# A change to a kernel

A Trainium2 kernel in raw Bass for eight cores. Each change is traced through the code before it is run; then its result is given, and at the end why.

## The inputs

From the reference program:

~~~python
kernel_name = 'mk_seq_preln_d1_jaxref_1024_a17713'
def setup_inputs(seed: int = 0):
    np.random.seed(seed)
    _w = jnp.asarray
    def _L0_attn_setup():
        import jax, jax.numpy as jnp
        import numpy as np
        import math
        N_HEADS = 16
        def _rope_tables(seq_len, head_dim):
            pos = jnp.arange(seq_len, dtype=jnp.float32)
            freqs = jnp.exp(jnp.arange(0, head_dim, 2, dtype=jnp.float32) * (-math.log(10000.0) / head_dim))
            angles = pos[:, None] * freqs[None, :]
            cos_emb = jnp.zeros((seq_len, head_dim), jnp.float32).at[:, 0::2].set(jnp.cos(angles))
            sin_emb = jnp.zeros((seq_len, head_dim), jnp.float32).at[:, 1::2].set(jnp.sin(angles))
            return (cos_emb, sin_emb)
        key = jax.random.key(seed)
        ks = jax.random.split(key, 5)
        B, S, D = (2, 2048, 1024)
        scale = 1.0 / math.sqrt(D)
        return {'x': jax.random.normal(ks[0], (B, S, D), jnp.float32), 'Wq': jax.random.normal(ks[1], (D, D), jnp.float32) * scale, 'Wk': jax.random.normal(ks[2], (D, D), jnp.float32) * scale, 'Wv': jax.random.normal(ks[3], (D, D), jnp.float32) * scale, 'Wo': jax.random.normal(ks[4], (D, D), jnp.float32) * scale}
    _L0_attn_in = _L0_attn_setup()
    def _L0_ffn_setup():
        import jax, jax.numpy as jnp
        import numpy as np
        EPS = 1e-05
        def rmsnorm(x):
            return x * jax.lax.rsqrt(jnp.mean(x * x, axis=-1, keepdims=True) + EPS)
        def act_quant(x):
            scale = 127.0 / jnp.clip(jnp.max(jnp.abs(x), axis=-1, keepdims=True), 1e-05)
            q = jnp.clip(jnp.round(x * scale), -128.0, 127.0) / scale
            return x + jax.lax.stop_gradient(q - x)
        def weight_quant(w):
            scale = 1.0 / jnp.clip(jnp.mean(jnp.abs(w)), 1e-05)
            q = jnp.clip(jnp.round(w * scale), -1.0, 1.0) / scale
            return w + jax.lax.stop_gradient(q - w)
        def bitlinear(x, w, b):
            xq = act_quant(rmsnorm(x))
            wq = weight_quant(w)
            return jnp.einsum('bsd,fd->bsf', xq, wq) + b
        key = jax.random.key(seed)
        k0, k1, k2 = jax.random.split(key, 3)
        B, S, D, F = (2, 8192, 1024, 4096)
        x = jax.random.normal(k0, (B, S, D), dtype=jnp.float32)
        w1 = jax.random.normal(k1, (F, D), dtype=jnp.float32) * (1.0 / np.sqrt(D))
        b1 = jnp.zeros((F,), dtype=jnp.float32)
        w2 = jax.random.normal(k2, (D, F), dtype=jnp.float32) * (1.0 / np.sqrt(F))
        b2 = jnp.zeros((D,), dtype=jnp.float32)
        return {'x': x, 'w1': w1, 'b1': b1, 'w2': w2, 'b2': b2}
    _L0_ffn_in = _L0_ffn_setup()
    _d = {
        "L0_attn_x": _L0_attn_in["x"],
        "L0_attn_Wq": _L0_attn_in["Wq"],
        "L0_attn_Wk": _L0_attn_in["Wk"],
        "L0_attn_Wv": _L0_attn_in["Wv"],
        "L0_attn_Wo": _L0_attn_in["Wo"],
        "L0_ffn_w1": _L0_ffn_in["w1"],
        "L0_ffn_b1": _L0_ffn_in["b1"],
        "L0_ffn_w2": _L0_ffn_in["w2"],
        "L0_ffn_b2": _L0_ffn_in["b2"],
    }
    _x0 = _d["L0_attn_x"]
    _d["L0_attn_x"] = jax.random.normal(jax.random.fold_in(jax.random.key(seed), 1), (4, 4096, 1024), dtype=_x0.dtype)
    del _x0
    return _d
~~~

## The kernel

This version passes the check below. Parts that the changes do not touch are left out, as marked.

~~~python
import math
from contextlib import ExitStack
import numpy as np
import concourse.bass as bass
import concourse.mybir as mybir
from concourse.bass_utils import run_bass_kernel_spmd
F32 = mybir.dt.float32
BF16 = mybir.dt.bfloat16
F16 = mybir.dt.float16
F8 = mybir.dt.float8e4
AF = mybir.ActivationFunctionType
ALU = mybir.AluOpType
AX = mybir.AxisListType.X
B, S, D, FF = 4, 4096, 1024, 4096
TQ = S // 2
NDC = D // 128
NP = 8
NTB = S // 512
NQB = TQ // 512
NKT = S // 128
NBLK = NQB * NP
NIT = NBLK * NKT
NTT = TQ // 128
EPS = 1e-5
RND = 1536.0
SCALE = 0.125
NE = 6
NKC = 9
# ... lines 29 to 39 stand in the diff
        self.slot = {}
# ... lines 41 to 51 stand in the diff
        self.slot[(kind, t, i)] = len(self.slot)
        if self.step < NSTEP:
            for _ in range(n):
                if self.free > 0:
                    self.free -= 1
                    self.burst[self.step] += 1
                    continue
                while self.credit <= 0:
                    self.step += 1
                    self.credit += self.share(self.step)
                if self.step >= NSTEP:
                    return
                self.ops[self.step] += 1
                self.credit -= cost
            self.slot_step[(kind, t, i)] = self.step
# ... lines 67 to 104 stand in the diff
        for t in range(t0 + 1, NTT):
            self.wo(t)
        for t in range(t0, NTT):
            self.rows_in(t, 0, 4)
            if t > t0:
                self.turn(t - 1)
# ... lines 111 to 117 stand in the diff
    nc = bass.Bass("TRN2", target_bir_lowering=False)
    def din(name, shape):
        return nc.dram_tensor(name, shape, F32, kind="ExternalInput").ap()
    x_tm = din("x_tm", [S, D])
    wqE = din("wqE", [D, 512])
    wkE = din("wkE", [D, 512])
    wvT = din("wvT", [D, D])
    woT = din("woT", [D, D])
    w1T = din("w1T", [D, FF])
    w2T = din("w2T", [FF, D])
    b1r = din("b1r", [1, FF])
    b2r = din("b2r", [1, D])
    cosT = din("cosT", [128, S])
    sinT = din("sinT", [128, S])
    eyef = din("eyef", [128, 128])
    hblk = din("hblk", [128, 128])
    y_out = nc.dram_tensor("y", [TQ, D], F32, kind="ExternalOutput").ap()
    kscr = nc.dram_tensor("kscr", [16, 32, 2, S], BF16).ap()
    qscr = nc.dram_tensor("qscr", [16, 32, 2, TQ], BF16).ap()
    vscr = nc.dram_tensor("vscr", [NP, 128, NKT, 128], BF16).ap()
    woscr = nc.dram_tensor("woscr", [D, D], BF16).ap()
    st_all = ExitStack()
    with st_all:
        def mk(stack, name, shape, dtype=F32):
            return stack.enter_context(nc.sbuf_tensor(name, shape, dtype))
        SEMS = [
            "sBAR", "dEYF", "dEYB", "dEYE", "dWk", "dWq", "dWv0", "dWv1", "dCS0",
            "dCS1", "dCS2", "dWOS",
            "dXa0", "dXa1", "dXa2", "dXa3", "dXa4", "dXa5", "dXa6", "dXa7",
            "dA0", "dA1", "dA2", "dA3", "aW1", "vST", "aR", "vZ", "gZ", "pZT", "aZT", "pKQ", "vKR",
            "aKS", "pN", "vN", "pV", "aVE", "dKS0", "dKS1", "dKS2", "dKS3", "dKS4",
# ... lines 149 to 155 stand in the diff
        ]
        SM = {n: st_all.enter_context(nc.semaphore(n)) for n in SEMS}
        eye_f = mk(st_all, "eye_f", [128, 128])
        eye_b = mk(st_all, "eye_b", [128, 128], BF16)
        eye_h = mk(st_all, "eye_h", [128, 128], F16)
        ones_f = mk(st_all, "ones_f", [128, 128])
        ones_b = mk(st_all, "ones_b", [128, 32], BF16)
        negG = mk(st_all, "negG", [128, NP])
        epsv = mk(st_all, "epsv", [128, 1])
        eps2v = mk(st_all, "eps2v", [128, 1])
        tinyv = mk(st_all, "tinyv", [128, 1])
        nrnd = mk(st_all, "nrnd", [128, 1])
        a1m = mk(st_all, "a1m", [128, 1])
        a2m = mk(st_all, "a2m", [128, 1])
        thr1 = mk(st_all, "thr1", [128, 1])
        nthr1 = mk(st_all, "nthr1", [128, 1])
        thr2 = mk(st_all, "thr2", [128, 1])
        nthr2 = mk(st_all, "nthr2", [128, 1])
        a1q = mk(st_all, "a1q", [128, 1])
        a2q = mk(st_all, "a2q", [128, 1])
        PS = st_all.enter_context(nc.psum_tensor("PS", [128, 4096], F32))
        block = st_all.enter_context(nc.Block())
        bar_k = [0]
        def barrier_all():
            k = bar_k[0] + 1
            def mkbar(e):
                e.drain().then_inc(SM["sBAR"], 1)
                e.wait_ge(SM["sBAR"], 5 * k)
# ... lines 184 to 189 left out
        Vp = [mk(st_all, "Vp0", [128, NKT, 128], BF16)]
        h = mk(st_all, "h", [128, FF])
        wst = [h[:, i * 1024:(i + 1) * 1024] for i in range(4)]
        WSEM = [SM[f"dWs{i}"] for i in range(4)]
# ... lines 194 to 225 left out
        KQ = []
        for kind in ("k", "q"):
            for i in range(4):
                KQ.append((0, kind, i))
# ... lines 230 to 250 left out
        def _(e):
            def load_rot(lo, hi, sem):
                e.dma_start(out=cos_s[:, lo:hi], in_=cosT[:, lo:hi]
                            ).then_inc(sem, 16)
                e.dma_start(out=sin_s[:, lo:hi], in_=sinT[:, lo:hi]
                            ).then_inc(sem, 16)
            def store_kq(n):
                tb, kind, i = KQ[n]
                scr = kscr if kind == "k" else qscr
# ... lines 260 to 265 left out
            def store_v(tb, lo, hi, sem):
                e.dma_start(out=vscr[lo:hi, :, 4 * tb:4 * tb + 4, :].rearrange(
                                "m p j d -> p m (j d)"),
                            in_=vst[tb % NVS][:, lo:hi, :, :].rearrange(
# ... lines 270 to 301 left out
            e.dma_start(out=Vp[0][:, NKT - 4:NKT, :],
                        in_=vscr[0, :, NKT - 4:NKT, :]
# ... lines 304 to 308 left out
        def _(e):
            def load_w(src, dst, sem):
                for hf in range(2):
                    e.dma_start(
                        out=dst[:, 4 * hf:4 * hf + 4, :],
                        in_=src[hf * 512:(hf + 1) * 512, :].rearrange(
# ... lines 315 to 326 left out
            for t in range(4, NKT):
# ... lines 328 to 335 left out
            for g in range(4):
                e.dma_start(out=wst[g], in_=w2T[g * 128:(g + 1) * 128, :]
                            ).then_inc(WSEM[g], 16)
# ... lines 339 to 343 left out
            e.dma_start(out=Vp[0][:, 0:NKT - 4, :],
                        in_=vscr[0, :, 0:NKT - 4, :]).then_inc(SM["dP1"], 16)
        @block.vector
        def _(e):
# ... lines 348 to 354 left out
            def stats(t):
                if t >= NKT:
# ... lines 357 to 366 left out
            def rot(n):
                tb, kind, i = KQ[n]
# ... lines 369 to 383 left out
            def normmax(n):
                tb, kind, i = KQ[n]
                dst = knm if kind == "k" else qnm
                e.wait_ge(SM["pN"], n + 1)
                e.reduce_max(dst[:, i, tb:tb + 1], bank(4 + n % 2), axis=AX
# ... lines 389 to 408 left out
            for n in range(8, NKQ):
                tb, kind, i = KQ[n]
                normmax(n - 3)
                rot(n)
                if kind == "k":
# ... lines 414 to 417 left out
            e.reduce_max(kqm[:, 0:4], knm[:], axis=AX)
            e.reduce_max(kqm[:, 4:8], qnm[:], axis=AX)
            e.wait_ge(SM["aW1"], 32)
            e.reduce_sum(w1s1[:], w1sum[:], axis=AX)
            e.drain().then_inc(SM["vG"], 1)
            e.wait_ge(SM["pG"], 1)
            e.reduce_max(g44[:], PS[0:4, 0:256].rearrange(
                "p (a b) -> p a b", b=64), axis=AX)
# ... lines 426 to 441 left out
        def _(e):
            e.wait_ge(SM["vG"], 1)
            def rstd(t):
                if t >= NKT:
# ... lines 446 to 452 left out
            def evac_z(t):
                if t >= NKT:
# ... lines 455 to 478 left out
            def load_x(t):
                if t >= NKT:
# ... lines 481 to 488 left out
            def load_w1(ch):
# ... lines 490 to 493 left out
                e.dma_start(
                    out=wst[ch % 4],
# ... lines 496 to 498 left out
            def w1abs(ch):
                e.wait_ge(ASEM[ch % 4], 16 * (ch // 4 + 1))
                e.activation(wst[ch % 4], wst[ch % 4], AF.Abs,
# ... lines 502 to 522 left out
            for tb in range(1, NTB - 1):
                for i in range(4):
# ... lines 525 to 537 left out
                    for _ in range(2 if (4 * (tb - 1) + i) % 3 == 2 else 1):
# ... lines 539 to 551 left out
        def _(e):
            e.wait_ge(SM["dEYB"], 16)
            def tr_z(t):
                if t >= NKT:
# ... lines 556 to 570 left out
            def proj_kq(n):
                tb, kind, i = KQ[n]
                w = wk_b if kind == "k" else wq_b
                if n in (0, 4):
                    e.wait_ge(SM["dWk" if kind == "k" else "dWq"], 32)
# ... lines 576 to 662 left out
        Vp.append(mk(st_all, "Vp1", [128, NKT, 128], BF16))
        Et = [mk(st_all, f"Et{i}", [128, 1024], BF16) for i in range(NE)]
        q1s = mk(st_all, "q1s", [128, D], F16)
        q1f = mk(st_all, "q1f", [128, NDC, 128], BF16)
        q2s = [mk(st_all, f"q2s{i}", [128, 1024], F16) for i in range(2)]
        q2f = mk(st_all, "q2f", [128, 32, 128], BF16)
        y1 = [mk(st_all, f"y1_{i}", [128, D]) for i in range(NY)]
        ctx = mk(st_all, "ctx", [128, NP, 512], BF16)
        b1b = mk(st_all, "b1b", [128, FF])
        b2b = mk(st_all, "b2b", [128, D])
        Dn = mk(st_all, "Dn", [128, 512])
        Cn = mk(st_all, "Cn", [128, 512])
        Tn = mk(st_all, "Tn", [128, 512])
        wgt = mk(st_all, "wgt", [128, 1024], BF16)
        w2sum = mk(st_all, "w2sum", [128, 32])
        w2s1 = mk(st_all, "w2s1", [128, 1])
        bs2 = mk(st_all, "bs2", [128, 2, 6])
        lnmv = mk(st_all, "lnmv", [128, 4, 2])
        mxn = mk(st_all, "mxn", [128, 4, 2])
        r2 = mk(st_all, "r2", [128, 4])
        s1c = mk(st_all, "s1c", [128, 4])
        k1c = mk(st_all, "k1c", [128, 4])
        c1o = mk(st_all, "c1o", [128, 4])
        tA = mk(st_all, "tA", [128, 4])
        tB = mk(st_all, "tB", [128, 4])
        ss4 = mk(st_all, "ss4", [128, 4])
        hm = mk(st_all, "hm", [128, 2])
        s2a = mk(st_all, "s2a", [128, 1])
        mx1 = mk(st_all, "mx1", [128, 1])
        rr = mk(st_all, "rr", [128, 1])
        am2 = mk(st_all, "am2", [128, 1])
# ... lines 694 to 699 stand in the diff
        def cV(b):
            return bank(6 if b < NP and b % 2 else 4)
        def cD(b):
            return bank(7 if b < NP and b % 2 else 5)
        SLOT = PLAN.slot
        K0 = SLOT[("wo", NTT - 4, 0)]
        TAIL_BANKS = [6 + K0 % 2, 6 + (K0 + 1) % 2, 0, 1, 2, 3, 4, 5]
        TAIL = range(NTT - 4, NTT)
        DONE = {}
        n_act = 0
        for (kind, t, i), k in SLOT.items():
            if kind == "t2" and t in TAIL:
                n_act += 1
                DONE[k] = (SM["aX"], n_act)
            else:
                DONE[k] = (SM["vX"], k + 1 - n_act)
        hk = [Kp[i].ap().bitcast(F32) for i in range(2)]
        qe = [Et[i].ap().bitcast(F16) for i in (4, 5)]
        def spare(t):
            return t in TAIL and t % 2 == 1
        def hs(t, lo, n):
            if spare(t):
                return hk[lo // 2048][:, lo % 2048:lo % 2048 + n]
            return h[:, lo:lo + n]
        def q2row(t, q):
            if t in TAIL and q >= 2:
                return qe[q - 2]
            return q2s[q % 2][:]
        def q2t(t):
            return Vp[0] if spare(t) else q2f
        q1b = q1s.ap().bitcast(BF16)
        q2b = [x.ap().bitcast(BF16) for x in q2s]
        DT2 = [SM["dT2a"], SM["dT2b"]]
        LATE = TAIL[0]
        def xbank(k):
            return bank(6 + k % 2 if k < K0 else TAIL_BANKS[(k - K0) % 8])
        @block.sync
        def _(e):
            def load_kvq(b):
                if b >= 2:
                    e.wait_ge(SM["pSC"], NKT * (b - 1))
                kv_pair(e, b, DK[b % 2])
                if b >= 2:
                    e.wait_ge(SM["pAV"], NKT * (b - 1))
                e.dma_start(out=Vp[b % 2][:], in_=vscr[b % NP]
# ... lines 745 to 751 stand in the diff
                e.dma_start(out=wo_v.rearrange("p (c f) -> p c f", f=1024)
                            [:, 0:NDC, :],
                            in_=woscr.rearrange("(c p) f -> p c f", p=128)
                            ).then_inc(SM["dWO"], 16)
            def flip1(t):
                e.wait_ge(SM["vQ1"], t + 1)
                if t:
                    e.wait_ge(SM["pX"], SLOT[("f1", t - 1, 7)] + 1)
                e.dma_start_transpose(q1f[:], q1b).then_inc(SM["dT1"], 16)
            def flip2(t, q):
                e.wait_ge(SM["vQ2"], 4 * t + q + 1)
                if t and q == 0:
                    e.wait_ge(SM["pX"], SLOT[("f2", t - 1, 1)] + 1)
                e.dma_start_transpose(q2f[:, 8 * q:8 * q + 8, :], q2b[q % 2]
                                      ).then_inc(DT2[q % 2], 16)
            load_kvq(1)
            for p in range(NSTEP):
                b, s = divmod(p, NKT // 2)
                if s == 0 and 1 <= b < NBLK - 1:
                    load_kvq(b + 1)
                    if b == 1:
                        e.dma_start(out=b1b[:], in_=b1r.partition_broadcast(128)
                                    ).then_inc(SM["dB"], 16)
                        e.dma_start(out=b2b[:], in_=b2r.partition_broadcast(128)
                                    ).then_inc(SM["dB"], 16)
                if p == STEPS - 1:
                    load_wo(0)
                if p == PLAN.ln[(p // STEPS - 1, 0)] if p >= STEPS else False:
                    flip1(4 * (p // STEPS - 1))
                for t in range(LATE):
                    if p == PLAN.gelu[t] and t % 4 < 3:
                        flip1(t + 1)
# ... lines 784 to 797 stand in the diff
                if g < 32 or g >= 64:
                    c = g % 32
                    e.dma_start(out=wst[g % 4],
                                in_=w2T[c * 128:(c + 1) * 128, :]
                                ).then_inc(WSEM[g % 4], 16)
                else:
                    c, q = divmod(g - 32, 4)
                    e.dma_start(out=wst[g % 4],
                                in_=w1T[c * 128:(c + 1) * 128,
                                        q * 1024:(q + 1) * 1024]
                                ).then_inc(WSEM[g % 4], 16)
            def load_x(fb):
                for t in range(4 * fb, 4 * fb + 4):
                    if t >= NY:
                        e.wait_ge(YS[t % NY], 16 * (t // NY))
                    e.dma_start(out=y1[t % NY][:],
                                in_=x_tm[t * 128:(t + 1) * 128, :]
                                ).then_inc(YL[t % NY], 16)
            def store_y(t):
                e.wait_ge(SM["vOUT"], t + 1)
# ... lines 818 to 823 stand in the diff
                e.tensor_tensor(y1[t % NY][:], y1[t % NY][:], b2b[:], ALU.add
                                ).then_inc(SM["gB2"], 1)
                if t >= 1:
                    store_y(t - 1)
                if t % 4 == 3 and t + 1 < NTT:
                    load_x(t // 4 + 1)
            store_y(NTT - 1)
            for i in range(NY):
                e.wait_ge(YS[i], 16 * len(range(i, NTT, NY)))
        @block.tensor
        def _(e):
            def score(it):
                b, j = divmod(it, NKT)
                K, Q = Kp[b % 2], Qp[b % 2]
                if it == 0:
                    e.wait_ge(SM["dP0"], 32)
                elif j == 0:
                    e.wait_ge(DK[b % 2], 32 * ((b + 1) // 2))
                if it >= 2:
                    e.wait_ge(SM["aEX"], it - 1)
                e.matmul(Sp[it % 2][:, 0:512], K[0:64, j * 128:(j + 1) * 128],
                         Q[0:64, :], start=True, stop=True,
                         tile_position=(0, 0), skip_group_check=True)
                e.matmul(Sp[it % 2][:, 512:1024],
                         K[64:128, j * 128:(j + 1) * 128], Q[64:128, :],
                         start=True, stop=True, tile_position=(64, 0),
                         skip_group_check=True).then_inc(SM["pSC"], 1)
            def values(it):
                b, j = divmod(it, NKT)
# ... lines 853 to 857 left out
                if j == 0:
                    if b >= 2:
                        e.wait_ge(SM["vEV"], b - 1 if b <= NP else b)
                    if b == 4:
                        e.wait_ge(SM["vW2s"], 2)
                e.wait_ge(SM["aEX"], it + 1)
                if it == NKT - 4:
                    e.wait_ge(SM["dV7"], 16)
                for r in range(4):
                    e.matmul(cV(b)[32 * r:32 * r + 32, :],
                             Vp[b % 2][:, j, 32 * r:32 * r + 32],
                             E[:, 512 * (r // 2):512 * (r // 2) + 512],
                             start=(j == 0), stop=(j == NKT - 1),
                             tile_position=(0, 32 * r), skip_group_check=True)
            def sums(it):
                b, j = divmod(it, NKT)
                for r in range(4):
                    E = Et[(it + r % 2) % NE]
                    mm = e.matmul(cD(b)[32 * r:32 * r + 32, :], ones_b[:],
                                  E[:, 512 * (r // 2):512 * (r // 2) + 512],
                                  start=(j == 0), stop=(j == NKT - 2),
                                  tile_position=(0, 32 * r),
                                  skip_group_check=True)
                    if r >= 2:
                        mm.then_inc(SM["pAV"], 1)
            def wait_slot(k):
                if 2 <= k < K0 + 2:
                    e.wait_ge(*DONE[k - 2])
                if k >= K0 + 8:
                    e.wait_ge(*DONE[k - 8])
            def side():
                for fb in range(NQB):
                    e.wait_ge(SM["vCTX"], NP * (fb + 1))
                    e.wait_ge(SM["dWO"], 16 * (fb + 1))
                    for w in range(4):
                        t = 4 * fb + w
                        yield from heads(t)
                        if t == LATE:
                            yield from turn1(t)
                    if fb == NQB - 1:
                        break
# ... lines 899 to 906 stand in the diff
                        yield from turn2(t - 1)
# ... lines 908 to 914 stand in the diff
                    yield from ffn2(NTT - 1, hf)
            def product(t, out, rows, w, start, stop):
                if t >= LATE:
                    return e.matmul(out, rows, w, start=start, stop=stop,
                                    skip_group_check=True)
                for r in range(4):
                    mm = e.matmul(out[32 * r:32 * r + 32, :],
                                  rows[:, 32 * r:32 * r + 32], w,
                                  start=start, stop=stop,
                                  tile_position=(0, 32 * r),
                                  skip_group_check=True)
                return mm
            def heads(t):
                w = t % 4
                for hf in range(2):
                    k = SLOT[("wo", t, hf)]
                    wait_slot(k)
                    for m in range(NP):
                        mm = product(
                            t, xbank(k), ctx[:, m, w * 128:(w + 1) * 128],
                            wo_v[:, m * 1024 + hf * 512:
                                 m * 1024 + hf * 512 + 512],
                            m == 0, m == NP - 1)
                        if m == NP - 1:
                            mm.then_inc(SM["pX"], 1)
                        yield
            def turn1(t):
# ... lines 942 to 944 left out
                for c in range(NDC):
# ... lines 946 to 950 left out
                    yield
            def ffn1(t, lo, hi):
                if t >= LATE:
# ... lines 954 to 956 left out
                for fc in range(lo, hi):
                    k = SLOT[("f1", t, fc)]
                    wait_slot(k)
                    for c in range(NDC):
# ... lines 961 to 966 left out
                        yield
            def turn2(t):
                for q in range(4):
# ... lines 970 to 972 left out
                    for c in range(8):
# ... lines 974 to 978 left out
                        yield
            def ffn2(t, hf):
                if hf == 0:
                    if t >= LATE:
                        e.wait_ge(*DONE[SLOT[("t2", t, 3)]])
                    else:
                        e.wait_ge(DT2[0], 32 * (t + 1))
                        e.wait_ge(DT2[1], 32 * (t + 1))
                k = SLOT[("f2", t, hf)]
                wait_slot(k)
                for fc in range(32):
                    mm = product(
                        t, xbank(k), q2t(t)[:, fc, :],
                        w2q[:, fc, hf * 512:(hf + 1) * 512],
                        fc == 0, fc == 31)
                    if fc == 31:
                        mm.then_inc(SM["pX"], 1)
                    yield
            units = side()
            score(0)
            for p in range(NSTEP):
                s = p % (NKT // 2)
                if p < STEPS:
# ... lines 1002 to 1006 left out
                if p > STEPS:
                    score(2 * p)
                if p != STEPS:
# ... lines 1010 to 1014 left out
                if p < STEPS:
                    score(2 * p + 2)
                if p == STEPS - 1:
                    score(2 * p + 3)
                for _ in range(PLAN.burst[p] + PLAN.ops[p]):
                    next(units)
                if p == 58:
                    e.wait_ge(SM["vW2s"], 1)
                    e.wait_ge(SM["vEV"], 3)
                    e.matmul(bank(4)[:, 0:1], ones_f[:], w2s1[:], start=True,
                             stop=True, skip_group_check=True
                             ).then_inc(SM["pW2s"], 1)
# ... lines 1027 to 1029 left out
            for _ in units:
                pass
        @block.scalar
        def _(e):
            def ln_chain(fb, part):
                w = slice(1, 4) if part else slice(0, 1)
                e.wait_ge(SM["vLN"], 2 * fb + part + 1)
# ... lines 1037 to 1041 left out
            def gelu(t):
                for hf in range(2):
                    e.wait_ge(*DONE[SLOT[("f1", t, 4 * hf + 3)]])
# ... lines 1045 to 1053 left out
            for it in range(NIT):
                p = it // 2
                m = (it // NKT) % NP
                if p >= STEPS and it % 2 == 0:
                    for (fb, part), step in PLAN.ln.items():
                        if p == step:
                            ln_chain(fb, part)
                    for t in range(NTT - 4):
                        if p == PLAN.gelu[t]:
                            gelu(t)
                        if p == PLAN.rms[t]:
# ... lines 1065 to 1073 left out
            for t in TAIL:
                gelu(t)
# ... lines 1076 to 1081 left out
                for q in range(4):
                    k = SLOT[("t2", t, q)]
                    e.wait_ge(SM["pX"], k + 1)
                    if q == 0:
                        e.wait_ge(SM["pX"], SLOT[("f2", t - 2, 1)] + 1)
                    e.activation(q2t(t)[:, 8 * q:8 * q + 8, :],
                                 xbank(k).bitcast(F16).rearrange(
                                     "p (c q) -> p c q", q=128),
                                 AF.Identity, bias=nrnd[:]
                                 ).then_inc(SM["aX"], 1)
        @block.vector
        def _(e):
            def ctx_copy(b):
                e.wait_ge(SM["pAV"], NKT * (b + 1))
                e.drain()
                e.tensor_copy(Dn[:], cD(b))
                e.tensor_copy(Cn[:], cV(b))
                e.drain().then_inc(SM["vEV"], 1)
                for r in range(4):
                    o = r ^ 1
                    e.tensor_copy(Tn[32 * r:32 * r + 32, :],
                                  Dn[32 * o:32 * o + 32, :])
                e.drain()
                e.tensor_tensor(Dn[:], Dn[:], Tn[:], ALU.add)
                e.drain()
            def ctx_recip(hf):
                e.reciprocal(Dn[:, hf * 256:(hf + 1) * 256],
                             Dn[:, hf * 256:(hf + 1) * 256])
            def ctx_mult(b):
                e.drain()
# ... lines 1112 to 1120 stand in the diff
                        e.drain()
                        e.reduce_sum(w2s1[:], w2sum[:], axis=AX
                                     ).then_inc(SM["vW2s"], 1)
                    return
                if g < 64:
                    c, q = divmod(g - 32, 4)
                    dst = w1q[:, c, q * 1024:(q + 1) * 1024]
                    th, nth = thr1, nthr1
                else:
# ... lines 1130 to 1139 stand in the diff
                e.wait_ge(SM["pW2s"], 1)
                e.tensor_scalar(a2m[:], bank(4)[:, 0:1], 1.0 / (D * FF), 1e-5,
                                ALU.mult, ALU.max)
                e.drain().then_inc(SM["vW2s"], 1)
                e.tensor_scalar(a2q[:], a2m[:], 1.0 / 127.0, None, ALU.mult)
                e.tensor_scalar(thr2[:], a2m[:], 0.5, None, ALU.mult)
                e.tensor_scalar(nthr2[:], a2m[:], -0.5, None, ALU.mult)
                e.drain()
            def ln_stats(t, w):
                yt = y1[t % NY]
                e.drain()
                for hf in range(2):
                    e.bn_stats(bs2[:, hf, :], yt[:, hf * 512:(hf + 1) * 512])
                e.reduce_max(mxn[:, w, 0:1], yt[:], axis=AX)
                e.tensor_reduce(mxn[:, w, 1:2], yt[:], AX, ALU.min)
                e.drain()
                e.bn_aggr(lnmv[:, w, :], bs2[:])
            def ln_scales(fb, part):
                w = slice(1, 4) if part else slice(0, 1)
                e.drain()
                e.tensor_tensor(tA[:, w], mxn[:, w, 0], lnmv[:, w, 0],
                                ALU.subtract)
                e.tensor_tensor(tB[:, w], lnmv[:, w, 0], mxn[:, w, 1],
                                ALU.subtract)
                e.drain()
                e.tensor_tensor(tA[:, w], tA[:, w], tB[:, w], ALU.max)
                e.wait_ge(SM["aLN"], 2 * fb + part + 1)
                e.drain()
# ... lines 1168 to 1183 left out
            def quant1(t):
                w = t % 4
                e.drain()
                if t:
                    e.wait_ge(SM["dT1"], 16 * min(t, LATE))
                q = e.tensor_scalar(q1s[:], y1[t % NY][:], s1c[:, w:w + 1],
                                    k1c[:, w:w + 1], ALU.mult, ALU.add)
                if t < LATE:
# ... lines 1192 to 1194 left out
            def h_stats(t, hf):
# ... lines 1196 to 1205 left out
                e.reduce_max(hm[:, hf:hf + 1], hs(t, hf * 2048, 2048), axis=AX,
                             apply_absolute_value=True)
            def h_sums(t):
# ... lines 1209 to 1211 left out
                e.reduce_sum(s2a[:], ss4[:], axis=AX).then_inc(SM["vSS"], 1)
                e.reduce_max(mx1[:], hm[:], axis=AX)
# ... lines 1214 to 1226 left out
            def quant2(t, q):
                e.drain()
                if t > LATE and q == 0:
                    e.wait_ge(SM["pX"], SLOT[("t2", t - 1, 3)] + 1)
                if t <= LATE and q < (4 if t < LATE else 2) and t + q // 2:
# ... lines 1232 to 1234 left out
                if t < LATE:
                    e.drain()
                    r = e.tensor_scalar(q2b[q % 2], q2row(t, q), RND, None,
                                        ALU.subtract)
                r.then_inc(SM["vQ2"], 1)
            def evac(kind, t, i):
                k = SLOT[(kind, t, i)]
                if kind == "wo":
                    yh = y1[t % NY][:, i * 512:(i + 1) * 512]
                    if i == 0:
                        e.wait_ge(YL[t % NY], 16 * (t // NY + 1))
                    e.wait_ge(SM["pX"], k + 1)
                    e.tensor_tensor(yh, xbank(k), yh, ALU.add
                                    ).then_inc(SM["vX"], 1)
                    if i == 1:
                        e.drain()
                        ln_stats(t, t % 4)
                        if t % 4 in (0, 3):
                            e.drain().then_inc(SM["vLN"], 1)
                elif kind == "t1":
                    e.wait_ge(SM["pX"], k + 1)
                    e.tensor_scalar(
                        q1f[:], xbank(k).bitcast(F16).rearrange(
                            "p (c q) -> p c q", q=128), RND, None,
                        ALU.subtract).then_inc(SM["vX"], 1)
                elif kind == "f1":
                    e.wait_ge(SM["pX"], k + 1)
                    e.scalar_tensor_tensor(
                        hs(t, i * 512, 512), xbank(k),
# ... lines 1264 to 1270 stand in the diff
            def norm_rows(fb, part):
                ln_scales(fb, part)
                if part == 0:
                    quant1(4 * fb)
            def quant_rows(t):
                h_scales(t)
                quant2(t, 0)
                quant2(t, 1)
            def ffn2_out(t, hf):
                k = SLOT[("f2", t, hf)]
                yh = y1[t % NY][:, hf * 512:(hf + 1) * 512]
                if hf == 0:
                    e.wait_ge(SM["gB2"], t + 1)
                e.wait_ge(SM["pX"], k + 1)
                e.scalar_tensor_tensor(yh, xbank(k), c2o[t % 2][:, 0:1], yh,
                                       ALU.mult, ALU.add
                                       ).then_inc(SM["vX"], 1)
                if hf == 1:
                    e.drain().then_inc(SM["vOUT"], 1)
            g = 0
            for p in range(NIT // 2):
                qb, ls = divmod(p, STEPS)
                s = p % (NKT // 2)
                if p >= NKT // 2:
                    b = p // (NKT // 2) - 1
                    if s == 1:
                        ctx_copy(b)
                    if s in (2, 3):
                        ctx_recip(s - 2)
# ... lines 1300 to 1306 stand in the diff
                        w2_scale()
# ... lines 1308 to 1313 stand in the diff
                for (fb, part), step in PLAN.ln.items():
# ... lines 1315 to 1328 stand in the diff
            ctx_recip(0)
            ctx_recip(1)
            ctx_mult(NBLK - 1)
            for u in SLOT:
# ... lines 1333 to 1339 stand in the diff
                    quant_rows(t + 1)
                    quant2(t + 1, 2)
                    quant2(t + 1, 3)
                if kind != "t2":
                    evac(*u)
                if kind == "wo" and i == 1 and t in (NTT - 4, NTT - 1):
                    norm_rows(NQB - 1, int(t == NTT - 1))
        barrier_all()
    return nc
def _rope_tables():
    pos = np.arange(S, dtype=np.float32)
    freqs = np.exp(np.arange(0, 64, 2, dtype=np.float32)
                   * np.float32(-math.log(10000.0) / 64.0)).astype(np.float32)
    ang = pos[:, None] * freqs[None, :]
    cosv = np.cos(ang).astype(np.float32).T
    sinv = np.sin(ang).astype(np.float32).T
    return np.tile(cosv, (4, 1)), np.tile(sinv, (4, 1))
_NC_CACHE = {}
def kernel(L0_attn_x, L0_attn_Wq, L0_attn_Wk, L0_attn_Wv, L0_attn_Wo,
           L0_ffn_w1, L0_ffn_b1, L0_ffn_w2, L0_ffn_b2):
    x = np.ascontiguousarray(np.asarray(L0_attn_x, dtype=np.float32))
    Wq = np.asarray(L0_attn_Wq, dtype=np.float32)
    Wk = np.asarray(L0_attn_Wk, dtype=np.float32)
    Wv = np.asarray(L0_attn_Wv, dtype=np.float32)
    Wo = np.asarray(L0_attn_Wo, dtype=np.float32)
    w1 = np.asarray(L0_ffn_w1, dtype=np.float32)
    b1 = np.asarray(L0_ffn_b1, dtype=np.float32)
# ... lines 1367 to 1380 left out
    def own_first(a, qh, axis):
        lo, hi = np.split(a, 2, axis=axis)
        pair = (hi, lo) if qh else (lo, hi)
        return np.ascontiguousarray(np.concatenate(pair, axis=axis))
# ... lines 1385 to 1388 left out
    for c in range(8):
        b, qh = c // 2, c % 2
        in_maps.append({
            "x_tm": own_first(x[b], qh, 0),
            "wqE": wqE_h, "wkE": wkE_h, "wvT": wvT_h, "woT": woT_h,
            "w1T": w1T_h, "w2T": w2T_h, "b1r": b1r_h, "b2r": b2r_h,
# ... lines 1395 to 1403 left out
~~~

## The check

Each version is built for the chip and then run in the instruction-level simulator with its race detector on. The run must end, and the outputs must be finite and agree with the reference within bounds. A version can fail by a data race, a semaphore race, a deadlock, NaN or inf, wrong values, a read of memory that it has not written, or a refusal by the build. The simulator fills memory that was never written with NaN and refuses most reads of bytes that still belong to an earlier tile.

## Change 1, to the kernel above

~~~diff
--- before.py
+++ after.py
@@ -29,11 +29,14 @@
 NVS = 3
 NY = 5
 STEPS = NP * NKT // 2
-RATE = 5.0
+NW = 84
+RATE = 3.8
 SHIFT = 3.6
 TR_COST = 0.4
 WO_STEP = 5
-BURST = 26
+WO_COST = 0.85
+LATE_FROM = 18
+BURST = 32
 NSTEP = NQB * STEPS
 class Plan:
     def __init__(self):
@@ -41,11 +44,15 @@
         self.slot_step = {}
         self.ops = [0] * NSTEP
         self.burst = [0] * NSTEP
-        self.ln, self.gelu, self.rms = {}, {}, {}
+        self.ln, self.gelu, self.stat = {}, {}, {}
+        self.rms, self.rms2 = {}, {}
         self.step, self.credit, self.free = STEPS, 0.0, 0
         for fb in range(NQB):
             self.one_block(fb)
         self.rows_out(NTT - 1)
+        n = 96 - NW
+        lo, hi = STEPS + LATE_FROM, self.rms[0] - 2
+        self.late = [lo + (hi - lo) * i // n for i in range(n)]
     def share(self, step):
         return RATE + {1: SHIFT, 2: -SHIFT}.get(step % (NKT // 2), 0.0)
     def new_slot(self, kind, t, i, n, cost):
@@ -67,38 +74,50 @@
     def not_before(self, step):
         if self.step < step:
             self.step, self.credit = step, self.share(step)
+    def free_step(self, step):
+        while step % (NKT // 2) in (14, 15, 0):
+            step += 1
+        return step
     def turn(self, t):
         for k in range(4):
             self.new_slot("t2", t, k, 8, TR_COST)
-    def rows_out(self, t):
-        for hf in range(2):
+    def rows_out(self, t, lo=0):
+        for hf in range(lo, 2):
             self.new_slot("f2", t, hf, 32, 1.0)
     def rows_in(self, t, lo, hi):
         for fc in range(lo, hi):
             self.new_slot("f1", t, fc, 8, 1.0)
     def wo(self, t):
         for hf in range(2):
-            self.new_slot("wo", t, hf, 8, 1.0)
+            self.new_slot("wo", t, hf, 8, WO_COST)
     def one_block(self, fb):
         self.not_before((fb + 1) * STEPS + WO_STEP)
         t0 = 4 * fb
         self.wo(t0)
-        self.ln[(fb, 0)] = self.step + 2
+        self.ln[(fb, 0)] = self.step + 3
         if fb == NQB - 1:
             return self.last_block()
         for t in range(t0 + 1, t0 + 4):
             self.wo(t)
-        self.ln[(fb, 1)] = self.step + 1
+        self.ln[(fb, 1)] = self.step + 3
         for t in range(t0, t0 + 4):
             self.rows_in(t, 0, 8)
-            g = self.step + 1
-            self.gelu[t], self.rms[t] = g, g + 6
+            g = self.gelu[t] = self.step + 1
+            self.stat[(t, 0)] = self.free_step(g + 1)
+            self.stat[(t, 1)] = self.free_step(self.stat[(t, 0)] + 1)
+            self.rms[t] = self.free_step(self.stat[(t, 1)] + 4)
             self.not_before(g)
             if t:
                 self.free = BURST
-                self.rows_out(t - 1)
-            self.not_before(g + 10)
-        assert self.rms[t0 + 3] + 3 < (fb + 2) * STEPS, self.rms
+                self.rows_out(t - 1, int(t == t0))
+            self.rms2[t] = self.free_step(max(self.rms[t] + 2, self.step + 1))
+            self.not_before(self.rms[t])
+        self.not_before(self.rms2[t] + 3)
+        self.new_slot("f2", t, 0, 32, 1.0)
+        for t in range(t0, t0 + 3):
+            assert self.slot_step[("f1", t + 1, 0)] > self.rms[t]
+            assert self.slot_step[("f1", t + 1, 4)] > self.rms2[t]
+        assert self.rms2[t0 + 3] + 1 < (fb + 2) * STEPS, self.rms2
     def last_block(self):
         t0 = NTT - 4
         self.new_slot("t1", t0, 0, 8, TR_COST)
@@ -111,7 +130,7 @@
             self.rows_in(t, 4, 8)
             if t + 1 < NTT:
                 self.new_slot("t1", t + 1, 0, 8, TR_COST)
-            self.rows_out(t - 1)
+            self.rows_out(t - 1, int(t == t0))
         self.turn(NTT - 1)
 PLAN = Plan()
 def build_nc():
@@ -149,7 +168,7 @@
             "dKS5", "dKS6", "dKS7", "dKS8", "dKS9",
             "dVS0", "dVS1", "dVS2", "dVS7", "dV7", "dP0", "dP1", "dHB", "vG", "pG", "aG",
             "dK0", "dK1", "dV0", "dV1", "pSC", "aEX", "pAV", "vEV", "vCTX",
-            "dB", "dWs0", "dWs1", "dWs2", "dWs3", "vWq", "vW2s", "pW2s",
+            "dB", "dWs0", "dWs1", "dWs2", "dWs3", "dWl0", "dWl1", "vWq", "vW2s", "pW2s",
             "dWO", "dT1", "dT2a", "dT2b", "dXr0", "dXr1", "dXr2", "dXr3", "dXr4", "dXr5",
             "pX", "vX", "aX", "aSQ", "vLN", "aLN", "vQ1", "gB2", "aGE", "vSS", "aRR",
             "vQ2", "vOUT", "dY0", "dY1", "dY2", "dY3", "dY4", "dY5",
@@ -694,6 +713,9 @@
         s2c = mk(st_all, "s2c", [128, 1])
         c2o = [mk(st_all, f"c2o{i}", [128, 1]) for i in range(2)]
         wo_v = h.ap().bitcast(BF16)
+        late = [q2f.ap().rearrange("p c q -> p (c q)").bitcast(F32)
+                [:, i * 1024:(i + 1) * 1024] for i in range(2)]
+        LSEM = [SM["dWl0"], SM["dWl1"]]
         YL = [SM[f"dXr{i}"] for i in range(NY)]
         YS = [SM[f"dY{i}"] for i in range(NY)]
         Sp = [PS[:, 0:1024], PS[:, 1024:2048]]
@@ -745,7 +767,7 @@
                             ).then_inc(DV[b % 2], 16)
             def load_wo(fb):
                 if fb == 0:
-                    e.wait_ge(SM["vWq"], 96)
+                    e.wait_ge(SM["vWq"], NW)
                     e.wait_ge(SM["dWOS"], 16)
                 else:
                     e.wait_ge(SM["vQ2"], 4 * 4 * fb)
@@ -784,14 +806,14 @@
                     if p == PLAN.rms[t]:
                         flip2(t, 0)
                         flip2(t, 1)
-                    if p == PLAN.rms[t] + 2:
+                    if p == PLAN.rms2[t]:
                         flip2(t, 2)
                         flip2(t, 3)
-                    if p == PLAN.rms[t] + 3 and t % 4 == 3:
+                    if p == PLAN.rms2[t] + 1 and t % 4 == 3:
                         load_wo(t // 4 + 1)
         @block.gpsimd
         def _(e):
-            for g in range(4, 96):
+            for g in range(4, NW):
                 e.wait_ge(SM["vWq"], g - 3)
                 if g == 64:
                     e.dma_start(out=woscr, in_=woT).then_inc(SM["dWOS"], 16)
@@ -818,6 +840,12 @@
                 e.dma_start(out=y_out[t * 128:(t + 1) * 128, :],
                             in_=y1[t % NY][:]).then_inc(YS[t % NY], 16)
             load_x(0)
+            for g in range(NW, 96):
+                if g >= NW + 2:
+                    e.wait_ge(SM["vWq"], g - 1)
+                e.dma_start(out=late[g % 2],
+                            in_=w2T[(g - 64) * 128:(g - 63) * 128, :]
+                            ).then_inc(LSEM[g % 2], 16)
             e.wait_ge(SM["dB"], 32)
             for t in range(NTT):
                 e.wait_ge(SM["vQ1"], t + 1)
@@ -899,8 +927,9 @@
                     for t in range(4 * fb, 4 * fb + 4):
                         yield from ffn1(t, 0, 8)
                         if t:
-                            for hf in range(2):
+                            for hf in range(int(t % 4 == 0), 2):
                                 yield from ffn2(t - 1, hf)
+                    yield from ffn2(4 * fb + 3, 0)
                 for t in TAIL:
                     yield from ffn1(t, 0, 4)
                     if t > LATE:
@@ -908,7 +937,7 @@
                     yield from ffn1(t, 4, 8)
                     if t + 1 < NTT:
                         yield from turn1(t + 1)
-                    for hf in range(2):
+                    for hf in range(int(t == LATE), 2):
                         yield from ffn2(t - 1, hf)
                 yield from turn2(NTT - 1)
                 for hf in range(2):
@@ -1112,9 +1141,14 @@
                 e.tensor_tensor(ctx[:, b % NP, :], Cn[:], Dn[:], ALU.mult
                                 ).then_inc(SM["vCTX"], 1)
             def w_chunk(g):
-                e.wait_ge(WSEM[g % 4], 16 * (g // 4 + 1))
+                if g < NW:
+                    e.wait_ge(WSEM[g % 4], 16 * (g // 4 + 1))
+                    src = wst[g % 4]
+                else:
+                    e.wait_ge(LSEM[g % 2], 16 * ((g - NW) // 2 + 1))
+                    src = late[g % 2]
                 if g < 32:
-                    e.reduce_sum(w2sum[:, g:g + 1], wst[g % 4], axis=AX,
+                    e.reduce_sum(w2sum[:, g:g + 1], src, axis=AX,
                                  apply_absolute_value=True
                                  ).then_inc(SM["vWq"], 1)
                     if g == 31:
@@ -1130,10 +1164,10 @@
                     dst = w2q[:, g - 64, :]
                     th, nth = thr2, nthr2
                 e.drain()
-                e.tensor_scalar(wgt[:], wst[g % 4], nth[:, 0:1], None,
+                e.tensor_scalar(wgt[:], src, nth[:, 0:1], None,
                                 ALU.is_lt)
                 e.drain()
-                e.scalar_tensor_tensor(dst, wst[g % 4], th[:, 0:1], wgt[:],
+                e.scalar_tensor_tensor(dst, src, th[:, 0:1], wgt[:],
                                        ALU.is_gt, ALU.subtract,
                                        saturate=False).then_inc(SM["vWq"], 1)
             def w2_scale():
@@ -1264,7 +1298,7 @@
                         c1o[:, t % 4:t % 4 + 1],
                         b1b[:, i * 512:(i + 1) * 512], ALU.mult,
                         ALU.add).then_inc(SM["vX"], 1)
-                    if i == 1 and t % 4 < 3:
+                    if i == 3 and t % 4 < 3:
                         quant1(t + 1)
                 else:
                     ffn2_out(t, i)
@@ -1300,7 +1334,7 @@
                     if s == 4:
                         ctx_mult(b)
                 if qb == 0:
-                    while g < 96 and 4 * g < 3 * (ls + 1):
+                    while g < NW and 4 * g < 3 * (ls + 1):
                         w_chunk(g)
                         g += 1
                     if ls == 60:
@@ -1308,6 +1342,10 @@
                     continue
                 if p == STEPS:
                     e.wait_ge(SM["dB"], 32)
+                if p in PLAN.late:
+                    for _ in range(PLAN.late.count(p)):
+                        w_chunk(g)
+                        g += 1
                 for u, step in PLAN.slot_step.items():
                     if step == p:
                         evac(*u)
@@ -1315,14 +1353,14 @@
                     if p == step:
                         norm_rows(fb, part)
                 for t in range(NTT - 4):
-                    if p == PLAN.gelu[t] + 1:
+                    if p == PLAN.stat[(t, 0)]:
                         h_stats(t, 0)
-                    if p == PLAN.gelu[t] + 2:
+                    if p == PLAN.stat[(t, 1)]:
                         h_stats(t, 1)
                         h_sums(t)
                     if p == PLAN.rms[t]:
                         quant_rows(t)
-                    if p == PLAN.rms[t] + 2:
+                    if p == PLAN.rms2[t]:
                         quant2(t, 2)
                         quant2(t, 3)
             ctx_copy(NBLK - 1)
@@ -1333,7 +1371,7 @@
                 if u in PLAN.slot_step:
                     continue
                 kind, t, i = u
-                if kind == "f2" and i == 0 and t < NTT - 1:
+                if kind == "f2" and i == int(t == LATE - 1) and t < NTT - 1:
                     h_stats(t + 1, 0)
                     h_stats(t + 1, 1)
                     h_sums(t + 1)
~~~

### Trace

1. Hunks in order.
 - Constants: NW=84, RATE 3.8, WO_COST, LATE_FROM, BURST 32.
 - Plan: adds `stat`, `rms2`, `late` and `free_step`. f2(t0+3,0) moves to the end of its block, and three asserts are added or changed.
 - SEMS: `dWl0`, `dWl1`.
 - `late[0..1]`: F32 views of `q2f`.
 - Sync: `load_wo(0)` waits NW; `flip2` q=2,3 moves to `rms2`; `load_wo` moves to `rms2+1`.
 - GpSimd: chunks 4..83 go to `wst`, and 84..95 to `late` after `load_x(0)`.
 - PE: `ffn2` order. Vector: `w_chunk` source, `quant1` at i==3, new step tests, tail trigger.

2. Are the views sound? `q2f` is 32*128 BF16 = 8192 bytes per partition, which is 2048 F32. The slices 0:1024 and 1024:2048 fill it exactly. The element offsets are aligned, and no SBUF is added.

3. Late DMA handshake.
 - g=84 and 85 start without a wait, into buffers that nobody has used in this phase.
 - g=86 reuses `late[0]` after `wait_ge(vWq, 85)`. `w_chunk(84)` makes vWq 85, so its read is over.
 - g=95 waits 94, which is chunk 93, in the same buffer.
 - Vector waits `16*((g-NW)//2+1)`: 84→16, 86→32, 95→96 on LSEM[1].
 - One DMA per semaphore is in flight at a time, so the count cannot be met early. The DMA page of the Trainium skill warns about two in flight sharing one semaphore; that does not arise here.

4. `wst` lives in `h`, and `load_wo(0)` overwrites all 16 KiB of it. It waits vWq ≥ 84, that is, chunks 0..83 consumed. GpSimd's last `wst` load is g=83. In step `ls`, `4*g < 3*(ls+1)` admits g=83 at ls=110, inside the 128 steps. Chunks 84..95 do not touch `h`. The `woscr` copy at g==64 still issues, so `dWOS` reaches 16.

5. Plan, block 0, by hand (STEPS=128, NSTEP=512).
 - Start at 133 with credit 3.8. wo(0,0) ends at 134 and wo(0,1) at 136, so ln(0,0)=139.
 - wo(3,1) ends at 147, so ln(0,1)=150.
 - rows_in(0) ends at 163: gelu=164, stat 165 and 166, rms=170, rms2=172.
 - late: lo=146, hi=168, giving 146,147,149,151,153,155,157,158,160,162,164,166. All are before 170.

6. Question: can `flip2(0,0)` write `q2f` while a late chunk is read or still landing? `flip2` waits vQ2 ≥ 1, which Vector raises in `quant_rows(0)` at 170, after chunk 95 at 166 and through `e.drain()`. Chunk 95 itself waited for LSEM. DMA write, Vector read and transpose write are therefore chained.

7. w2q rows 20..31 are now written in steps 146..166. Their first reader, ffn2(0,0), waits DT2, which follows vQ2, which follows the drained Vector work. w1q ends with chunk 63, still in the first 128 steps. thr2 was set at ls==60.

8. Do the asserts hold?
 - t=1 starts at 170. f1(1,0) ends at 171 > 170, and f1(1,4) at 180 > 172.
 - f1(1,7) ends at 186: gelu=187, stat 188 and 189, rms=193. rms[1] falls on the boosted step, which could let eight ops finish in it.
 - The 32 free ops put f2(0,0) at 187, and f2(0,1) ends at 195. rms2=196.
 - The step is already 195, so f1(2,0) ends at 197 > 193 and f1(2,4) at 205 > 196.
 - f1(2,7) reaches an exact credit tie at 211, so it ends at 211 or 212 by rounding. With 211: gelu 212, rms 218, f2(1,1) at 220, rms2 221, f1(3,0) 222, f1(3,4) 230. With 212: rms 219, rms2 222→225 by `free_step`, f1(3,0) 223, f1(3,4) 231. Both satisfy the asserts.
 - t=3: gelu 237..239, stat0 moved to 241, rms 246, rms2 248; 249 < 256.

9. Blocks 1 and 2 start at 261 and 389, the same position modulo 16. For t=4, rows_out(3,1) is 32 ops, all free at 292, so credit is reset at rms 298 just as at 170. The pattern repeats.

10. Does `h` survive? f1(t+1,0..3) overwrite columns 0:2048 only after rms[t], where quant2 q=0,1 have read them; columns 2048: follow rms2. Evacuation is on Vector as well, and the gelu of t+1 on Scalar waits DONE of those slots. `load_wo(1)` at 249 waits vQ2 ≥ 16.

11. PE order against SLOT.
 - Block: wo ×4, then f1(t), then f2(t-1) from hf 1 when t%4==0, then f2(t0+3,0). `range(int(t % 4 == 0), 2)` and `yield from ffn2(4 * fb + 3, 0)` match the plan.
 - Tail: `range(int(t == LATE), 2)` matches `rows_out(t - 1, int(t == t0))`. DONE counts therefore agree with Vector order.

12. f2(3,0) runs in 251..259, before heads(4), and f2(3,1) runs at 292. `q2f` must last until then: `flip2(4,0)` waits pX past f2(3,1). c2o[1] is next rewritten for t=5. y1[3]: `load_x(1)` fills buffers 4,0,1,2, so tile 3 keeps its own.

13. f2(11,0) starts at 507 and runs out at step 512, so it gets no `slot_step`. Its first matmuls are already counted in `ops`, PE finishes it in `for _ in units`, and the Vector tail evacuates it first because it is absent from slot_step. `i == int(t == LATE - 1)` then starts h_stats(12) at f2(11,1), after f1(12). wo(12,1) waits DONE of f2(11,0), which does not depend on it.

14. Deadlock over sync?
 - flip2(1,0) at 193 waits f2(0,1), which PE finishes at 195 with K/V loaded by earlier sync entries.
 - Vector's quant2(1,2) waits that flip at 196, after its own evac at 195. `max(self.rms[t] + 2, self.step + 1)` gives that order.
 - GpSimd leaves the late loop when vWq is 94, before rms[0], so gB2 for f2(0,0) is not held up.

15. quant1 at i==3: f1(0,3) ends at 155, after s1c[1:4] at 150. flip1(1) comes at 164. In the tail, f1(12,3) precedes turn1(13). `q1s` is guarded by dT1, and in the tail by the earlier evac of t1.

16. `wgt` is reused in 146..166, next to gelu(0) and h_stats(0). Whether a left-out line also uses `wgt` as scratch is not visible. The printed users are on Vector, with drains.

17. Weighing: no fault was found in printed code. The riskiest access is the late DMA into `q2f`, closed by `wait_ge(SM["vWq"], g - 1)` on reuse and by `flip2`'s vQ2 wait at the end. The remaining doubt is hidden scratch use and the credit tie, which was harmless both ways. The forecast is a pass.

Verdict before the run: it passes the check (chance of passing: 82 in 100).

### Result

The version passed the check.

## Why change 1 passed

A near version deadlocked:

~~~text
DeadlockException: Deadlock detected!
simulate(): machine quiescent with 5 timeline(s) still parked — deadlock:
  Core 0: ACT waits for DVE, DVE waits for ACT.
  Core 0: ACT is stuck at I-25043 (EventSemaphore, just before kernel.py:1066): vLN (Sem192) is 6 and must be >= 7. DVE I-27231 (Drain, just before kernel.py:1194) would add 1, but comes 45 instructions after I-27186, where DVE is stuck; 1 more instruction would add to it.
[cut]
~~~

From that version to this one:

~~~diff
--- before.py
+++ after.py
@@ -1372,5 +1372,5 @@
                     continue
                 kind, t, i = u
-                if kind == "f2" and i == 0 and t < NTT - 1:
+                if kind == "f2" and i == int(t == LATE - 1) and t < NTT - 1:
                     h_stats(t + 1, 0)
                     h_stats(t + 1, 1)
~~~

The fragile place is the Vector tail, where `h_stats(12, ...)` is started by an f2 slot of tile 11. This change issues f2(11,0) at the end of block 2, at step 507. Its 32 products run past NSTEP = 512, so it gets no `slot_step` and becomes the first entry of the tail loop, ahead of wo(12,0).

`if kind == "f2" and i == int(t == LATE - 1)` moves the start for that tile to f2(11,1). `last_block` places that slot after all of f1(12).

The near version kept `i == 0`. Vector then entered `h_stats(12, 0)` before `evac("wo", 12, 1)`, which raises vLN to 7. The message shows the cycle. ACT waits for vLN ≥ 7, which is `2 * fb + part + 1` for fb = 3, part 0. The Drain that would raise it comes 45 instructions after the point where Vector is stuck. Vector's own wait is in left-out lines; likely it is for the output of `gelu(12)`, which ACT reaches later.

In the kernel before the change both f2(11) slots followed f1(12), so `i == 0` was right there. The rule comes from the code: Vector runs its stream in order, so a wait must not stand before the work that leads to its increment.

On a chip. No chip run of this version is shown, and a pass in the simulator leaves that open.

The trace in hindsight. The forecast was right. Step 13 decided it: f2(11,0) overruns step 512, is evacuated first in the tail, and `i == int(t == LATE - 1)` holds h_stats(12) until f2(11,1), after f1(12). Step 11 checked the matching PE order.

The recounted plan agrees: rms 170 and 193, rms2 172 and 196, the tie at f1(2,7), f2(3,0) in 251..259, the twelve late steps, and chunk 83 at ls = 110.

Step 14's wait of quant2(1,2) on the flip, and step 12's rewriting of `c2o`, rest on left-out lines. The run settles, in the simulator, step 16's doubt about `wgt` and the credit tie.

To carry over. When a change moves one half of a two-part slot earlier in a plan, check every place that uses that half as a trigger for other work. In an in-order engine stream, the triggered wait must still come after the increments that its producer needs.
